# GRU recurrence followed by an expert-choice mixture-of-experts feed-forward layer

A Trainium2 kernel in raw Bass, and a series of changes to it. Each change is traced through the code, then its result is given.

A loop of `T` steps runs the GRU: TensorE accumulates gate products in the `gates` banks, ScalarE applies tanh, and VectorE forms the new state, while expert and router matmuls fill in from `FIRST` on. VectorE, with ScalarE for the exponential, turns the router logits into softmax scores `Sc`, one expert to a group of partitions, and splits them into 16-bit halves `upper` and `lower`. A search of 7 upper and 8 lower rounds finds each expert's threshold: VectorE counts two candidates, ScalarE counts the third with a Sign pass, TensorE sums the counts per expert into `log_ps`, and VectorE moves the threshold. Ties at the threshold are ranked with a scan, the chosen scores become weights through a matmul, and `add_x` combines expert output, weight and `x` before the store. Order between engines, and between dependent VectorE instructions, comes from explicit semaphores such as `cnt_own`, `cnt_act`, `cnt_all`, `cand_ready` and `soft`.

## The inputs

The reference program's inputs, by name, type and shape:

~~~text
x: float32 [16, 256, 512]
cond_2048: float32 [16, 512]
L0_cond_W_ih: float32 [512, 1536]
L0_cond_W_hh: float32 [512, 1536]
L0_cond_b_ih: float32 [1536]
L0_cond_b_hh: float32 [1536]
L0_ffn_router_w: float32 [512, 16]
L0_ffn_router_b: float32 [16]
L0_ffn_expert_w: float32 [512, 512]
L0_ffn_expert_b: float32 [512]
~~~

## The kernel

This version passes the check below. Parts that the changes do not touch are left out, as marked.

~~~python
import concourse.bass as bass
from concourse import mybir
from contextlib import ExitStack
def gru_expert_choice_kernel(nc, x, cond, w_ih, w_hh, b_ih, b_hh, router_w, router_b, expert_w, expert_b, out):
    F32, F16, BF16, U16 = mybir.dt.float32, mybir.dt.float16, mybir.dt.bfloat16, mybir.dt.uint16
    ALU = mybir.AluOpType
    ACT = mybir.ActivationFunctionType
    AX = mybir.AxisListType
    B, T, D = x.shape
    NE = router_w.shape[1]
    P = 128
    Q = 32
    J = P // Q
    K = D // P
    KH = K // 2
    G = 3
    S = Q // B
    TT = P // B
    NT = T // TT
    NB = T // S
    CAP = (B * T) // NE
    NG = 4
    NI = P // NE
    QUAD = 4
    SEG = B * NG
    HC = KH * Q
    IN, R_, Z_, HN = 0, HC, 2 * HC, 3 * HC
    GC = 4 * HC
    PAIRS = 3
    GROUP = 2 * S
    GROUPS = T // GROUP
    UPPER_ROUNDS, LOWER_ROUNDS = 14 // 2, 16 // 2
    XS = 16
    SOFT_AT, EXP_AT = [4, 5, 6, 12, 13, 14, 15], 7
    PAD = P
    IN_LOOP = 12
    UNITS = K * 4
    FIRST = 18
    PORTIONS = [4, 3, 3, 3, 3]
    TURN = GROUP * len(PORTIONS)
    BANKS = 6
    LAST_UNITS, SOFTMAX_UNITS, ROUND_UNITS = [3, 6, 6, 6], 21, 10
    BEYOND_UNITS, TIE_UNITS = [[7, 5], [7, 4]], 8
    EVACUATED = 9
    IN_PSUM = IN_LOOP + EVACUATED
    PSUM_PLACES = [0, 1, 2, 3, 4, 7, 12, 16, 21, 26, 31]
    stored_tiles, psum_tiles = iter(range(IN_PSUM)), iter(range(IN_PSUM, NT))
    OUT_ORDER = [next(psum_tiles if i in PSUM_PLACES else stored_tiles) for i in range(NT)]
    QUARTERS = [2, 3, 0, 1]
    FAR = 8192.0
    SCALE = 2.0 ** 64
    BY_TOKEN = "p (b g t) -> p b g t"
    FFN_LOADS = (3 + NI + K) * 16
    X_DMAS = J * S * 16
    x_blocks = x.rearrange("b (n r j) (k i c) -> n i r b (j k) c", j=J, r=S, k=K, i=J)
    x_rows = x.rearrange("b (n t) d -> n b t d", t=TT)
    out_rows = out.rearrange("b (n t) d -> n b t d", t=TT)
    ctx = ExitStack()
    with ctx:
        def sb(name, shape, dt=F32):
            return ctx.enter_context(nc.sbuf_tensor(name, shape, dt))
        def pb(name, shape):
            return ctx.enter_context(nc.psum_tensor(name, shape, F32))
        def sem(name):
            return ctx.enter_context(nc.semaphore(name))
# ... lines 66 to 70 left out
        br = sb("br", [P, 1])
        bias = sb("bias", [P, 2, GC])
        zeros = sb("zeros", [P, SEG])
        zeros16 = sb("zeros16", [P, D], BF16)
# ... lines 75 to 91 left out
        def tile(n):
            return tok[:, PAD + n * D:PAD + (n + 1) * D]
# ... lines 94 to 96 left out
        ident = tile(NT - 4)[:, 0:P]
        ones = tile(NT - 4)[0:1, P:P + Q]
        bih, bhh = (tok[0:1, PAD + n * D:PAD + (n + G) * D].rearrange("p (g c) -> p g c", g=G) for n in (NT - 8, NT - 12))
        xs = sb("xs", [P, XS, D])
        def xs_tile(n):
            late = n - XS
            if late < 0:
                return xs[:, n, :]
            if late < K * G:
                return whh[:, late // G, late % G, :]
            return w_sums[:, :, :, :, :].rearrange("p s k g c -> p (s k g c)")[:, (late - K * G) * D:(late - K * G + 1) * D]
        free = [wih[:, c // G, c % G, :] for c in range(G * K)]
        chosen, side, tie, prefix, rank = (free[c] for c in range(5))
        columns_of_wih = wih[:, :, :, :].rearrange("p k g c -> p (k g c)")
        no_prefix = columns_of_wih[:, (1 + G) * D - 1:(1 + G) * D]
        prefix_ends = columns_of_wih[:, (1 + G) * D + TT - 1:(2 + G) * D:TT]
        prefix_starts = columns_of_wih[:, (1 + G) * D - 1:(2 + G) * D - 1:TT]
        lower = free[7].bitcast(U16)[:, 0:D]
        junk = [free[9].bitcast(U16)[:, 0:D], free[10].bitcast(U16)[:, 0:D], free[11].bitcast(U16)[:, 0:D], free[8].bitcast(U16)[:, 0:D]]
        scores_by_expert = sb("scores_by_expert", [P, D])
        Sc = scores_by_expert[:, :]
        upper_bits = sb("upper_bits", [P, D], U16)
        upper = upper_bits[:, :]
        by_token_scores = sb("by_token_scores", [P, P])
        scores = by_token_scores[:, :].rearrange("p (n e) -> p n e", e=NE)
        same_expert = sb("same_expert", [P, P], F16)
        before = sb("before", [P, P], F16)
        group_of = sb("group_of", [P, NI])
        row = sb("row", [P, P // NE])
        row_inv = sb("row_inv", [P, P // NE])
        thr_upper = sb("thr_upper", [P, 1])
        thr_lower = sb("thr_lower", [P, 1])
        thr = sb("thr", [P, 1])
        target = sb("target", [P, 3])
        cand = sb("cand", [P, 3])
        steps = sb("steps", [P, 2, 6])
        base = sb("base", [P, 3])
        thr_away = sb("thr_away", [P, 1])
        beyond = sb("beyond", [P, 1])
        edge = sb("edge", [P, 1])
        cnt = sb("cnt", [P, 3], F16)
        cnt_beyond = sb("cnt_beyond", [P, 2], F16)
        reached = sb("reached", [P, 3])
        n_reached = sb("n_reached", [P, 1])
        need_base = sb("need_base", [P, 1])
        need = sb("need", [P, 1])
        R = sb("R", [P, SEG], F16)
        others = sb("others", [P, 1 + SEG])
        scan_b = sb("scan_b", [P, SEG])
        fit = sb("fit", [P, SEG])
        weight = sb("weight", [P, NG, NI])
        gates = [[pb(f"gates{pair}{a}", [P, D]) for a in range(2)] for pair in range(PAIRS)]
        ffn_ps = pb("ffn_ps", [P, D])
        log_ps = pb("log_ps", [P, NG, P])
        ffn_ring = [gates[2][0], gates[2][1], gates[0][0], gates[0][1], ffn_ps, gates[1][0]]
        cnt_ps = log_ps[:, 0, 0:3]
        R_total_ps = gates[1][1][:, 0:SEG]
        R_before_ps = gates[1][1][:, SEG:2 * SEG]
        weight_ps = gates[1][1][:, 2 * SEG:2 * SEG + NG * NI]
        cnt_beyond_ps = [gates[1][1][:, 2 * SEG + NG * NI:2 * SEG + NG * NI + 1], log_ps[:, 0, 3:4]]
        def bank(n):
            return ffn_ps if n < IN_LOOP else ffn_ring[(n - IN_LOOP) % BANKS]
        wih_loaded = [sem(f"wih_loaded{kc}") for kc in range(K)]
        whh_loaded = [sem(f"whh_loaded{kc}") for kc in range(K)]
        b_loaded = sem("b_loaded")
        ffn_w_loaded = sem("ffn_w_loaded")
        start_zeroed = sem("start_zeroed")
        ones_ready = sem("ones_ready")
        ident_ready = sem("ident_ready")
        zeros16_ready = sem("zeros16_ready")
        pad_cleared = sem("pad_cleared")
        wih_turned = sem("wih_turned")
# ... lines 169 to 211 left out
        log_done = sem("log_done")
        soft = sem("soft")
        log_taken = sem("log_taken")
        soft_exp = sem("soft_exp")
        shifted = sem("shifted")
        cand_ready = sem("cand_ready")
        cnt_own = sem("cnt_own")
        cnt_all = sem("cnt_all")
        thr_moved = sem("thr_moved")
        thr_turned = sem("thr_turned")
        key_ready = sem("key_ready")
        beyond_ready = sem("beyond_ready")
        cnt_act = sem("cnt_act")
        reached_ready = sem("reached_ready")
        R_ready = sem("R_ready")
        R_summed = sem("R_summed")
        edge_ready = sem("edge_ready")
        side_ready = sem("side_ready")
        chosen_ready = sem("chosen_ready")
        weight_done = sem("weight_done")
        xs_loaded = [sem(f"xs_loaded{p}") for p in range(4)]
        out_ready = sem("out_ready")
        stored = sem("stored")
        ctx.enter_context(nc.allow_low_precision(reason="whole numbers of at most D, exact in float16"))
        block = ctx.enter_context(nc.Block())
        @block.sync
        def _(sp):
            def load_x(n):
                for i in range(J):
                    for r in range(S):
                        rows = slice(Q * i + B * r, Q * i + B * (r + 1))
                        sp.dma_start(x_in[rows, n % 2, :].rearrange("p (jk c) -> p jk c", c=Q),
                                     x_blocks[n, i, r]).then_inc(x_loaded[n % 2], 16)
# ... lines 245 to 261 left out
            def load_xs(n):
                sp.dma_start(xs_tile(n), x_rows[n]).then_inc(xs_loaded[n // 8], 16)
# ... lines 264 to 274 left out
            for n in range(XS, NT):
                if n > XS:
                    sp.wait_ge(cnt_all, n - XS)
                load_xs(n)
            for i in range(0, NT, 2):
# ... lines 280 to 285 left out
            def then_step(ins):
                nonlocal step
                step += 1
                ins.then_inc(masks_step, 1)
                pool.wait_ge(masks_step, step)
            def fill(out_, columns, p):
                return nc.gpsimd.affine_select(out=out_, in_=out_, pattern=[*[[0, c] for c in columns], [-1, NE]],
                                               compare_op=ALU.not_equal, fill=1.0, base=-p, channel_multiplier=1)
# ... lines 294 to 316 left out
        def _(act):
            act.dma_start(bih[:, 0, :], b_ih.rearrange("(o g c) -> o g c", o=1, g=G)[:, 2]).then_inc(b_loaded, 16)
            act.dma_start(bih[:, 1:, :], b_ih.rearrange("(o g c) -> o g c", o=1, g=G)[:, 0:2]).then_inc(b_loaded, 16)
            act.dma_start(bhh, b_hh.rearrange("(o g c) -> o g c", o=1, g=G)).then_inc(b_loaded, 16)
            act.dma_start(h0, cond).then_inc(h0_loaded, 16)
            act.wait_ge(start_zeroed, 1)
            nc.scalar.activation(warm[:, 1:2], warm[:, 0:1], ACT.Tanh)
            def preset_bank(ps, a):
                return nc.scalar.activation(ps[:, 0:GC], bias[:, a, :], ACT.Copy)
            def preset_hn(ps, a):
                return nc.scalar.activation(ps[:, HN:GC], bias[:, a, HN:GC], ACT.Copy)
            def begin_group(g):
                preset_hn(gates[2 * g % PAIRS][1], 1)
                preset_bank(gates[2 * g % PAIRS][0], 0).then_inc(first_preset, 1)
            def copy_p1(g):
                act.wait_ge(p1_done, g)
                first, second = gates[2 * g % PAIRS]
                nc.scalar.activation(second[:, IN:HN], first[:, IN:HN], ACT.Copy).then_inc(p1_copied, 1)
            def copy_p6(g):
                third, fourth = gates[(2 * g + 1) % PAIRS]
                if g == 1:
                    act.wait_ge(bias_turned, 1)
                preset_bank(fourth, 1).then_inc(fourth_preset, 1)
                preset_hn(third, 0)
                act.wait_ge(p6_done, g)
                nc.scalar.activation(third[:, IN:HN], gates[2 * g % PAIRS][1][:, IN:HN], ACT.Copy).then_inc(p6_copied, 1)
            def take_p5(g):
                act.wait_ge(p5_done, g)
                nc.scalar.activation(p5[:, :], gates[(2 * g + 1) % PAIRS][1][:, IN:HN], ACT.Copy).then_inc(p5_taken, 1)
            def take_p7(g):
                act.wait_ge(p7_done, g)
                nc.scalar.activation(p7[:, :], gates[(2 * g + 1) % PAIRS][0][:, IN:HN], ACT.Copy).then_inc(p7_taken, 1)
            def tanh_rz(t, a):
                act.wait_ge(gh_done[a], t + 1)
                nc.scalar.activation(th[a][:, :, :].rearrange("p g c -> p (g c)"), gates[t // S % PAIRS][a][:, R_:HN], ACT.Tanh,
                                     scale=0.5).then_inc(th_ready[a], 1)
            def tanh_n(t, a):
                act.wait_ge(v_ready[a], t + 1)
                nc.scalar.activation(n_t[a][:, :], v[a][:, :], ACT.Tanh).then_inc(n_ready[a], 1)
            def preset_ffn(n):
                earlier = [m for m in range(min(n, IN_PSUM)) if bank(m) is bank(n)]
                if earlier:
                    act.wait_ge(ffn_stored, earlier[-1] + 1)
                nc.scalar.activation(bank(n)[:, :], be[:, :], ACT.Copy).then_inc(ffn_preset, 1)
            def store_ffn(n):
                act.wait_ge(ffn_done, n + 1)
                act.wait_ge(log_done, n // QUAD + 1)
                nc.scalar.activation(tile(n), bank(n)[:, :], ACT.Copy).then_inc(ffn_stored, 1)
            def exp_scores(g):
                act.wait_ge(shifted, g + 1)
                nc.scalar.activation(scores, scores, ACT.Exp).then_inc(soft_exp, 1)
            act.wait_ge(bias_summed, 1)
            for a in range(2):
                nc.scalar.activation(bias[:, a, :], gates[0][a][:, 0:GC], ACT.Copy).then_inc(bias_ready, 1)
            act.wait_ge(bias_ready, 2)
            for a in range(2):
                preset_bank(gates[1][a], a).then_inc(preset[a], 1)
            act.wait_ge(h0_ready, 1)
            begin_group(1)
            for t in range(T):
# ... lines 377 to 393 left out
                if t == FIRST - GROUP:
                    act.wait_ge(ffn_w_loaded, FFN_LOADS)
                    preset_ffn(0)
                n, portion = divmod(t - FIRST + GROUP, TURN)
# ... lines 398 to 404 left out
                    preset_ffn(IN_LOOP + 2)
                    preset_ffn(IN_LOOP + 3)
                    store_ffn(IN_LOOP - 1)
                    preset_ffn(IN_LOOP + 4)
            preset_ffn(IN_LOOP + 5)
            exp_scores(NG - 1)
            def count_third(r, key):
                act.wait_ge(cand_ready, r)
                nc.scalar.activation(junk[2], key, ACT.Sign, bias=cand[:, 2:3],
                                     accum_out=cnt[:, 2:3]).then_inc(cnt_act, 1)
            def count_beyond(half, key):
                act.wait_ge(beyond_ready, half + 1)
                nc.scalar.activation(junk[3], key, ACT.Sign, bias=beyond[:, :],
                                     accum_out=cnt_beyond[:, half:half + 1]).then_inc(cnt_act, 1)
            for r in range(1, UPPER_ROUNDS + LOWER_ROUNDS + 1):
                if r == 1:
                    act.wait_ge(key_ready, NG)
                if r == UPPER_ROUNDS + 1:
                    count_beyond(0, upper)
                    act.wait_ge(key_ready, NG + 1)
                count_third(r, upper if r <= UPPER_ROUNDS else lower)
                if r % 2:
                    store_ffn(IN_LOOP + r // 2)
                else:
                    preset_ffn(IN_LOOP + BANKS + r // 2 - 1)
            act.wait_ge(edge_ready, 1)
            nc.scalar.activation(side.rearrange(BY_TOKEN, b=B, g=NG), Sc.rearrange("p (g b t) -> p b g t", g=NG, b=B), ACT.Sign,
                                 bias=edge[:, :], scale=SCALE).then_inc(side_ready, 1)
            count_beyond(1, lower)
            preset_ffn(IN_LOOP + EVACUATED + BANKS - 2)
            store_ffn(IN_PSUM - 1)
            preset_ffn(IN_PSUM + BANKS - 1)
            for i in range(NT):
                if OUT_ORDER[i] >= IN_PSUM and OUT_ORDER[i] + BANKS < NT:
                    act.wait_ge(out_ready, i + 1)
                    preset_ffn(OUT_ORDER[i] + BANKS)
                if i % 2:
                    act.wait_ge(out_ready, i + 1)
                    act.dma_start(out_rows[OUT_ORDER[i]], tile(OUT_ORDER[i])).then_inc(stored, 16)
        @block.tensor
        def _(pe):
            def by_tile(w, kc, a):
                return w[:, kc, 0:G, a * HC * J:(a + 1) * HC * J].rearrange("p g (k j c) -> p j g k c", j=J, c=Q)
            def project(q, a, kc):
                for j in range(J):
                    mm = nc.tensor.matmul(gates[q][a][Q * j:Q * (j + 1), IN:HN].rearrange("b (g k c) -> b g k c", g=G, k=KH),
                                          xT[:, 0, kc, Q * q:Q * (q + 1)], by_tile(wih, kc, a)[:, j],
                                          start=False, stop=(kc == K - 1), skip_group_check=True)
                return mm
            def product(ps, rows, columns):
                for k in range(KH):
                    for j in range(J):
                        mm = nc.tensor.matmul(ps[Q * j:Q * (j + 1), IN:HN].rearrange("b (g k c) -> b g k c", g=G, k=KH),
                                              rows(k), columns(k, j), start=False, stop=(k == KH - 1), skip_group_check=True)
                return mm
            def part(half, a):
                return lambda k, j: by_tile(wih, half * KH + k, a)[:, j]
            def t3(k, j):
                return wih[:, 0:G, G, k * HC * J:(k + 1) * HC * J].rearrange("p g (k j c) -> p j g k c", j=J, c=Q)[:, j]
            def w_sum(i):
                return lambda k, j: w_sums[:, i, k, :, :].rearrange("p g (k j c) -> p j g k c", j=J, c=Q)[:, j]
            def x_part(g, block, half):
                n, first = g // 2, (g % 2 * 2 + block) * Q
                return lambda k: xT[:, n % 2, half * KH + k, first:first + Q]
            def x_sum(g, i):
                return lambda k: xS[:, g // 2 % 2, i - 1, k, g % 2, :]
# ... lines 471 to 535 left out
            def expert(units, widest=1):
                nonlocal unit
                last = min(unit + units, NT * UNITS)
                while unit < last:
                    n, kc, quarter = unit // UNITS, unit % UNITS // 4, unit % 4
                    width = widest if quarter == 0 and unit + widest <= last else 1
                    unit += width
                    cols = slice(quarter * P, (quarter + width) * P)
                    if kc == 0 and quarter == 0:
                        pe.wait_ge(ffn_preset, n + 1)
                    for j in range(J):
                        mm = nc.tensor.matmul(bank(n)[Q * j:Q * (j + 1), cols], tile(n)[:, kc * P + Q * j:kc * P + Q * (j + 1)],
                                              we[:, kc, cols], start=False, stop=(kc == K - 1), skip_group_check=True)
                    if kc == K - 1 and quarter + width == 4:
                        mm.then_inc(ffn_done, 1)
            def router(quad):
                g, hi = quad // 2, quad % 2
                if hi == 0 and g:
                    pe.wait_ge(log_taken, g)
                for kc in range(K):
                    if quad == NT // QUAD - 1 and kc % KH == 0:
                        pe.wait_ge(h_ready[kc // KH], T)
                    for j in range(J):
                        mm = nc.tensor.matmul(log_ps[Q * j:Q * (j + 1), g, :], wr[:, hi, kc, :],
                                              tile(quad * QUAD + j)[:, kc * P:(kc + 1) * P],
                                              start=False, stop=(kc == K - 1), skip_group_check=True)
                mm.then_inc(log_done, 1)
            def set_bits(ps):
                for j in range(J):
                    mm = nc.tensor.matmul(ps[Q * j:Q * (j + 1), :], zeros16[:, 0:Q], zeros16[:, :], start=True, stop=True,
                                          skip_group_check=True)
                return mm
# ... lines 568 to 618 left out
            expert(SOFTMAX_UNITS)
            def sum_by_expert(ps, of, mask=same_expert):
                for j in range(J):
                    mm = nc.tensor.matmul(ps[Q * j:Q * (j + 1), :], mask[:, Q * j:Q * (j + 1)], of,
                                          start=True, stop=True, skip_group_check=True)
                return mm
            def sum_counts(r, third):
                pe.wait_ge(cnt_act, third)
                pe.wait_ge(cnt_own, r)
                sum_by_expert(cnt_ps, cnt[:, :]).then_inc(cnt_all, 1)
            def sum_beyond(half, counted):
                expert(BEYOND_UNITS[half][0], widest=4)
                pe.wait_ge(cnt_act, counted)
                sum_by_expert(cnt_beyond_ps[half], cnt_beyond[:, half:half + 1]).then_inc(cnt_all, 1)
                expert(BEYOND_UNITS[half][1], widest=4)
            pe.wait_ge(masks_ready, 1)
            for r in range(1, UPPER_ROUNDS):
                sum_counts(r, r)
                expert(ROUND_UNITS, widest=4)
            sum_counts(UPPER_ROUNDS, UPPER_ROUNDS)
            sum_beyond(0, UPPER_ROUNDS + 1)
            for r in range(UPPER_ROUNDS + 1, UPPER_ROUNDS + LOWER_ROUNDS):
                sum_counts(r, r + 1)
                expert(ROUND_UNITS, widest=4)
            sum_counts(UPPER_ROUNDS + LOWER_ROUNDS, UPPER_ROUNDS + LOWER_ROUNDS + 1)
            sum_beyond(1, UPPER_ROUNDS + LOWER_ROUNDS + 2)
            pe.wait_ge(R_ready, 1)
            sum_by_expert(R_total_ps, R[:, :])
            sum_by_expert(R_before_ps, R[:, :], before).then_inc(R_summed, 1)
            expert(TIE_UNITS, widest=4)
            for i, g in enumerate(QUARTERS):
                pe.wait_ge(chosen_ready, i + 1)
                for j in range(J):
                    mm = nc.tensor.matmul(weight_ps[Q * j:Q * (j + 1), g * NI:(g + 1) * NI], chosen[:, g * P + Q * j:g * P + Q * (j + 1)],
                                          group_of[:, :], start=True, stop=True, skip_group_check=True)
                mm.then_inc(weight_done, 1)
            expert(NT * UNITS, widest=4)
        @block.vector
        def _(dve):
            V = nc.vector
# ... lines 659 to 662 left out
            def turn_x(n, k):
                if k == 0:
                    dve.wait_ge(x_loaded[n % 2], (n + 1) // 2 * X_DMAS)
                V.transpose(xT[:, n % 2, k, :].rearrange("p (r j b) -> p j r b", r=S, j=J),
                            x_in[:, n % 2, :].rearrange("p (j k c) -> p k j c", j=J, k=K)[:, k]).then_inc(xT_ready, 1)
            def sum_x(n, i):
                by_part = xT[:, n % 2, :, :].rearrange("p (half k) (g block q) -> p half block k g q", half=2, g=2, block=2)
                a11, a21, a12, a22 = (by_part[:, half, block] for half in range(2) for block in range(2))
                s1, s2 = (xS[:, n % 2, c] for c in range(2))
                in0, in1, op = {1: (a21, a22, ALU.add), 2: (s1, a11, ALU.subtract), 3: (a11, a21, ALU.subtract),
                                4: (a12, s2, ALU.subtract)}[i]
                if i == 1:
                    dve.wait_ge(xT_ready, (n + 1) * K)
                if i == 2 or i == 4:
                    dve.wait_ge(xS_ready, n * 4 + i // 2)
                V.tensor_tensor(xS[:, n % 2, i - 1], in0, in1, op).then_inc(xS_ready, 1)
            def add_p5(g):
                dve.wait_ge(p5_taken, g)
                second = gates[2 * g % PAIRS][1]
                V.tensor_tensor(second[:, IN:HN], second[:, IN:HN], p5[:, :], ALU.add).then_inc(p5_added, 1)
            def add_p7(g):
                dve.wait_ge(p7_taken, g)
                fourth = gates[(2 * g + 1) % PAIRS][1]
                V.tensor_tensor(fourth[:, IN:HN], fourth[:, IN:HN], p7[:, :], ALU.add).then_inc(p7_added, 1)
            dve.wait_ge(x_first_turned, 1)
            for k in range(K):
                V.tensor_copy(xT[:, 0, k, :].rearrange("p (t b) -> p b t", t=TT),
                              ffn_ps[:, k * P:(k + 1) * P].rearrange("p (b t) -> p b t", b=B)).then_inc(xT_ready, 1)
            dve.wait_ge(h0_turned, 1)
            V.tensor_copy(h0_t, gates[2][0][:, 0:K * B]).then_inc(h0_ready, 1)
            dve.wait_ge(h0_ready, 1)
            V.tensor_scalar(half_h[:, :, :], h0_t.rearrange("p (k b) -> p k b", k=K), 0.5, None, ALU.mult).then_inc(half_h_ready, 1)
            for kc in range(K):
                dve.wait_ge(wih_loaded[kc], 16)
# ... lines 697 to 704 left out
            dve.wait_ge(w_summed, 1)
            V.tensor_tensor(w_sums[:, 0], T3, b11, ALU.add).then_inc(w_summed, 1)
            dve.wait_ge(w_summed, 2)
            V.tensor_tensor(w_sums[:, 1], b21, w_sums[:, 0], ALU.subtract).then_inc(w_summed, 1)
# ... lines 709 to 712 left out
            dve.wait_ge(first_preset, 1)
            V.tensor_tensor(bias[:, 1, IN:HN], bias[:, 1, IN:HN], bias[:, 0, IN:HN], ALU.subtract).then_inc(bias_turned, 1)
            def step(t):
                s = t % S
# ... lines 717 to 720 left out
                def take_r(a):
                    dve.wait_ge(th_ready[a], t + 1)
                    V.scalar_tensor_tensor(u[a][:, :], th[a][:, 0, :], 1.0, ps[a][:, HN:GC], ALU.add, ALU.mult).then_inc(u_ready[a], 1)
                def add_in(a):
                    dve.wait_ge(u_ready[a], t + 1)
                    V.scalar_tensor_tensor(v[a][:, :], u[a][:, :], 0.5, ps[a][:, IN:R_], ALU.mult, ALU.add).then_inc(v_ready[a], 1)
                def turn_z(a):
                    V.transpose(zT[a][:, :, :].rearrange("p k q -> p (k q)"), th[a][:, 1, :]).then_inc(zT_ready[a], 1)
                def take_z(a):
                    dve.wait_ge(zT_ready[a], t + 1)
                    dve.wait_ge(half_h_ready, t + 1)
                    V.scalar_tensor_tensor(z_h[a][:, :, :], zT[a][:, :, rows], 1.0, half_h[:, chunks[a], :], ALU.add, ALU.mult)
                def turn_n(a):
                    dve.wait_ge(n_ready[a], t + 1)
                    V.transpose(nT[a][:, :, :].rearrange("p k q -> p (k q)"), n_t[a][:, :]).then_inc(nT_ready[a], 1)
                def take_n(a):
                    dve.wait_ge(nT_ready[a], t + 1)
                    V.scalar_tensor_tensor(new_n[a][:, :, :], zT[a][:, :, rows], 1.0, nT[a][:, :, rows],
                                           ALU.subtract, ALU.mult).then_inc(new_n_ready[a], 1)
                def new_state(a):
                    dve.wait_ge(new_n_ready[a], t + 1)
                    V.scalar_tensor_tensor(by_chunk[:, chunks[a]], new_n[a][:, :, :], -0.5, z_h[a][:, :, :],
                                           ALU.mult, ALU.add).then_inc(h_ready[a], 1)
                take_r(0)
                add_in(0)
# ... lines 746 to 758 left out
                if t + 1 < T:
                    V.tensor_scalar(half_h[:, :, :], by_chunk, 0.5, None, ALU.mult).then_inc(half_h_ready, 1)
            chain = 0
            def mark(ins):
                nonlocal chain
                chain += 1
                ins.then_inc(soft, 1)
                return chain
            def link(ins):
                mark(ins)
                dve.wait_ge(soft, chain)
            def soften(g, i):
                cols = slice(g * P, (g + 1) * P)
                def by_row(of):
                    return of[:, :].unsqueeze(2).broadcast_to([P, P // NE, NE])
                if chain:
                    dve.wait_ge(soft, chain)
                if i == 0:
                    dve.wait_ge(log_done, 2 * g + 2)
                    V.transpose(by_token_scores[:, :], log_ps[:, g, :]).then_inc(log_taken, 1)
                if i == 1:
                    dve.wait_ge(log_taken, g + 1)
# ... lines 781 to 790 left out
                if i == 6:
                    link(V.transpose(Sc[:, cols], by_token_scores[:, :]))
                    V.tensor_copy(upper[:, cols], S_halves[:, cols, 1]).then_inc(key_ready, 1)
            S_halves = Sc.bitcast(U16).rearrange("p (n two) -> p n two", two=2)
            def start_search(thr_part, rounds):
                V.memset(thr_part[:, :], 0.0)
                for c in range(3):
                    unit = float(1 << 2 * rounds - 2)
                    V.memset(steps[:, 0, c:c + 1], (unit, 2 * unit, -3 * unit)[c])
                    V.memset(steps[:, 0, 3 + c:4 + c], (unit, unit, -unit)[c])
                    last = V.memset(cand[:, c:c + 1], (unit, 2 * unit, 0.5 - 3 * unit)[c])
                last.then_inc(cand_ready, 1)
# ... lines 803 to 805 left out
            for t in range(T):
                n, tt = t // TT, t % TT
                step(t)
                if t == 2 * TT:
                    dve.wait_ge(ffn_w_loaded, FFN_LOADS)
                    V.tensor_scalar(log_ps[:, :, :], log_ps[:, :, :], br[:, 0:1], None, ALU.add).then_inc(log_biased, 1)
                at = tt - 2 if n == 0 else tt
                if n + 1 < NT and 0 <= at < 2:
# ... lines 814 to 828 left out
            for i in range(len(SOFT_AT)):
                soften(NG - 1, i)
            dve.wait_ge(key_ready, NG)
            def count(key):
                for c in range(2):
                    last = V.tensor_scalar(junk[c], key, cand[:, c:c + 1], None, ALU.is_ge, ALU.add,
                                           accum_out=cnt[:, c:c + 1])
                last.then_inc(cnt_own, 1)
            def prepare(thr_part, new, moved):
                V.tensor_scalar(thr_away[:, :], thr_part[:, :], -1.0, 0.5, ALU.mult, ALU.add).then_inc(thr_turned, 1)
                V.tensor_scalar(steps[:, 1 - new, :], steps[:, new, :], 0.25, None, ALU.mult)
                V.scalar_tensor_tensor(base[:, 0:2], steps[:, new, 0:2], 0.25, thr_part[:, :].broadcast_to([P, 2]),
                                       ALU.mult, ALU.add)
                dve.wait_ge(thr_turned, moved + 1)
                V.scalar_tensor_tensor(base[:, 2:3], steps[:, new, 2:3], 0.25, thr_away[:, :], ALU.mult, ALU.add)
            def reach(r, moved):
                dve.wait_ge(cnt_all, r)
                V.scalar_tensor_tensor(reached[:, :], cnt_ps[:, 0:3], 1.0, target[:, :], ALU.mult, ALU.is_ge,
                                       accum_out=n_reached[:, :]).then_inc(reached_ready, 1)
                dve.wait_ge(reached_ready, moved + 1)
            def move(out_, thr_part, last_steps):
                V.scalar_tensor_tensor(out_, steps[:, last_steps, 3:4], n_reached[:, :], thr_part[:, :],
                                       ALU.mult, ALU.add).then_inc(thr_moved, 1)
            def refine(r, moved, thr_part, key, new, turned):
                reach(r, moved)
                V.scalar_tensor_tensor(cand[:, :], steps[:, 1 - new, 3:6], n_reached[:, :],
                                       base[:, :], ALU.mult, ALU.add).then_inc(cand_ready, 1)
                move(thr_part[:, :], thr_part, 1 - new)
                dve.wait_ge(cand_ready, moved + 2)
                count(key)
                dve.wait_ge(thr_moved, moved + 1)
                prepare(thr_part, new, turned)
# ... lines 861 to 865 left out
            def move_beyond(last_steps):
                V.scalar_tensor_tensor(beyond[:, :], steps[:, last_steps, 5:6], n_reached[:, :], beyond[:, :],
                                       ALU.mult, ALU.add).then_inc(beyond_ready, 1)
            def start_beyond(turned):
                dve.wait_ge(thr_turned, turned)
                link(V.tensor_scalar(beyond[:, :], thr_away[:, :], -1.0, None, ALU.add))
            start_beyond(UPPER_ROUNDS)
            reach(UPPER_ROUNDS, UPPER_ROUNDS - 1)
            move(thr_upper[:, :], thr_upper, 0)
            move_beyond(0)
            dve.wait_ge(thr_moved, UPPER_ROUNDS)
            V.scalar_tensor_tensor(lower, upper, thr_upper[:, :], S_halves[:, :, 0], ALU.is_equal, ALU.mult)\
                .then_inc(key_ready, 1)
            V.tensor_copy(thr[:, :].bitcast(U16)[:, 1:2], thr_upper[:, :])
            dve.wait_ge(beyond_ready, 1)
            start_search(thr_lower, LOWER_ROUNDS)
            V.memset(no_prefix, 0.0)
            V.memset(others[:, 0:1], 0.0)
            dve.wait_ge(cand_ready, UPPER_ROUNDS + 1)
            dve.wait_ge(key_ready, NG + 1)
            count(lower)
            N = float(B * T)
            dve.wait_ge(cnt_all, UPPER_ROUNDS + 1)
            above_half = cnt_beyond_ps[0]
            V.tensor_scalar(target[:, 0:2], above_half.broadcast_to([P, 2]), -0.5, CAP - 0.5 * N, ALU.mult, ALU.add)
            V.tensor_scalar(target[:, 2:3], above_half, -1.0, 2 * CAP - 2 * N, ALU.mult, ALU.add)
            target_set = mark(V.tensor_scalar(need_base[:, :], above_half, -0.5, CAP - N, ALU.mult, ALU.add))
            prepare(thr_lower, 0, UPPER_ROUNDS)
            dve.wait_ge(soft, target_set)
            LOW = UPPER_ROUNDS + 2
            with dve.Fori(0, (LOWER_ROUNDS - 1) // 2) as q:
                refine(q * 2 + LOW, q * 2 + UPPER_ROUNDS, thr_lower, lower, 1, q * 2 + UPPER_ROUNDS + 1)
                refine(q * 2 + LOW + 1, q * 2 + UPPER_ROUNDS + 1, thr_lower, lower, 0, q * 2 + UPPER_ROUNDS + 2)
            ALL_ROUNDS = UPPER_ROUNDS + LOWER_ROUNDS
            refine(ALL_ROUNDS, ALL_ROUNDS - 2, thr_lower, lower, 1, ALL_ROUNDS - 1)
            start_beyond(ALL_ROUNDS)
            reach(ALL_ROUNDS + 1, ALL_ROUNDS - 1)
            move(thr[:, :].bitcast(U16)[:, 0:1], thr_lower, 1)
            move_beyond(1)
            dve.wait_ge(thr_moved, ALL_ROUNDS)
            V.tensor_scalar(edge[:, :], thr[:, :], -SCALE, None, ALU.mult).then_inc(edge_ready, 1)
            S_by_token = Sc.rearrange("p (g b t) -> p b g t", g=NG, b=B)
            link(V.tensor_scalar(tie.rearrange(BY_TOKEN, b=B, g=NG), S_by_token, thr[:, :], None, ALU.is_equal))
            link(V.tensor_tensor_scan(prefix, tie, zeros16[:, :], 0.0, ALU.add, ALU.add))
            V.tensor_tensor(R[:, :], prefix_ends, prefix_starts, ALU.subtract).then_inc(R_ready, 1)
            dve.wait_ge(side_ready, 1)
            mark(V.scalar_tensor_tensor(rank, side, -FAR, prefix, ALU.mult, ALU.add))
            dve.wait_ge(cnt_all, ALL_ROUNDS + 2)
            mark(V.tensor_scalar(need[:, :], cnt_beyond_ps[1], -0.5, need_base[:, :], ALU.mult, ALU.add))
            for p in range(4):
                dve.wait_ge(xs_loaded[p], 8 * 16)
            dve.wait_ge(R_ready, 1)
            dve.wait_ge(R_summed, 1)
            link(V.tensor_tensor(others[:, 1:], R_total_ps, R[:, :], ALU.subtract))
            link(V.tensor_tensor_scan(scan_b[:, :], zeros[:, :], others[:, 0:SEG], need[:, 0:1], ALU.add, ALU.subtract))
            link(V.tensor_tensor(fit[:, :], scan_b[:, :], R_before_ps, ALU.subtract))
            fits = prefix.rearrange(BY_TOKEN, b=B, g=NG)
            ranks = rank.rearrange(BY_TOKEN, b=B, g=NG)
            fit_by_token = fit[:, :].rearrange("p (b g) -> p b g", b=B)
            fits_set = {}
            def compare(g):
                fits_set[g] = mark(V.tensor_tensor(fits[:, :, g], ranks[:, :, g],
                                                   fit_by_token[:, :, g].unsqueeze(2).broadcast_to([P, B, TT]), ALU.is_le))
            def choose(g):
                dve.wait_ge(soft, fits_set[g])
                cols = slice(g * P, (g + 1) * P)
                V.tensor_tensor(chosen[:, cols].rearrange("p (b t) -> p b t", b=B),
                                Sc[:, cols].rearrange("p (b t) -> p b t", b=B), fits[:, :, g],
                                ALU.mult).then_inc(chosen_ready, 1)
            def take_weights(places):
                dve.wait_ge(weight_done, places.stop)
                g = min(QUARTERS[places])
                link(V.tensor_copy(weight[:, g:g + 2, :], weight_ps.rearrange("p (g i) -> p g i", g=NG)[:, g:g + 2, :]))
            def add_x(i):
                n = OUT_ORDER[i]
                if n < IN_PSUM:
                    dve.wait_ge(ffn_stored, n + 1)
                else:
                    dve.wait_ge(ffn_done, n + 1)
                g, column = n // 8, 2 * (n % QUAD) + n // QUAD % 2
                V.scalar_tensor_tensor(tile(n), tile(n) if n < IN_PSUM else bank(n)[:, :], weight[:, g, column:column + 1],
                                       xs_tile(n),
                                       ALU.mult, ALU.add).then_inc(out_ready, 1)
            compare(QUARTERS[0])
            compare(QUARTERS[1])
# ... lines 951 to 962 left out
_INS = ["x", "cond_2048", "L0_cond_W_ih", "L0_cond_W_hh", "L0_cond_b_ih", "L0_cond_b_hh", "L0_ffn_router_w",
        "L0_ffn_router_b", "L0_ffn_expert_w", "L0_ffn_expert_b"]
def kernel(**inputs):
# ... lines 966 to 971 left out
    for name in _INS:
        a = _np.ascontiguousarray(inputs[name])
        arrays[f"in_{name}"] = a
        args.append(nc.dram_tensor(f"in_{name}", a.shape, _mybir.dt.from_np(a.dtype), kind="ExternalInput").ap())
    shape = inputs["x"].shape
    args.append(nc.dram_tensor("out", shape, _mybir.dt.from_np(_np.dtype("float32")), kind="ExternalOutput").ap())
# ... lines 978 to 981 left out
~~~

## The check

Each version is built for the chip and then run in the instruction-level simulator with its race detector on. The run must end, and the outputs must be finite and agree with the reference within bounds. A version can fail by a data race (a PSUM bank conflict among them), a semaphore race, a deadlock, NaN or inf, wrong values, a read of memory that it has not written, or a refusal by the build. The simulator fills memory that was never written with NaN and refuses most reads of bytes that still belong to an earlier tile.

## Change 1, to the kernel above

~~~diff
--- before.py
+++ after.py
@@ -48,8 +48,6 @@
     OUT_ORDER = [next(psum_tiles if i in PSUM_PLACES else stored_tiles) for i in range(NT)]
     QUARTERS = [2, 3, 0, 1]
     FAR = 8192.0
-    SCALE = 2.0 ** 64
-    BY_TOKEN = "p (b g t) -> p b g t"
     FFN_LOADS = (3 + NI + K) * 16
     X_DMAS = J * S * 16
     x_blocks = x.rearrange("b (n r j) (k i c) -> n i r b (j k) c", j=J, r=S, k=K, i=J)
@@ -106,7 +104,7 @@
                 return whh[:, late // G, late % G, :]
             return w_sums[:, :, :, :, :].rearrange("p s k g c -> p (s k g c)")[:, (late - K * G) * D:(late - K * G + 1) * D]
         free = [wih[:, c // G, c % G, :] for c in range(G * K)]
-        chosen, side, tie, prefix, rank = (free[c] for c in range(5))
+        chosen, above, tie, prefix, rank = (free[c] for c in range(5))
         columns_of_wih = wih[:, :, :, :].rearrange("p k g c -> p (k g c)")
         no_prefix = columns_of_wih[:, (1 + G) * D - 1:(1 + G) * D]
         prefix_ends = columns_of_wih[:, (1 + G) * D + TT - 1:(2 + G) * D:TT]
@@ -133,7 +131,6 @@
         base = sb("base", [P, 3])
         thr_away = sb("thr_away", [P, 1])
         beyond = sb("beyond", [P, 1])
-        edge = sb("edge", [P, 1])
         cnt = sb("cnt", [P, 3], F16)
         cnt_beyond = sb("cnt_beyond", [P, 2], F16)
         reached = sb("reached", [P, 3])
@@ -225,8 +222,6 @@
         reached_ready = sem("reached_ready")
         R_ready = sem("R_ready")
         R_summed = sem("R_summed")
-        edge_ready = sem("edge_ready")
-        side_ready = sem("side_ready")
         chosen_ready = sem("chosen_ready")
         weight_done = sem("weight_done")
         xs_loaded = [sem(f"xs_loaded{p}") for p in range(4)]
@@ -427,9 +422,6 @@
                     store_ffn(IN_LOOP + r // 2)
                 else:
                     preset_ffn(IN_LOOP + BANKS + r // 2 - 1)
-            act.wait_ge(edge_ready, 1)
-            nc.scalar.activation(side.rearrange(BY_TOKEN, b=B, g=NG), Sc.rearrange("p (g b t) -> p b g t", g=NG, b=B), ACT.Sign,
-                                 bias=edge[:, :], scale=SCALE).then_inc(side_ready, 1)
             count_beyond(1, lower)
             preset_ffn(IN_LOOP + EVACUATED + BANKS - 2)
             store_ffn(IN_PSUM - 1)
@@ -884,14 +876,13 @@
             dve.wait_ge(cand_ready, UPPER_ROUNDS + 1)
             dve.wait_ge(key_ready, NG + 1)
             count(lower)
+            prepare(thr_lower, 0, UPPER_ROUNDS)
             N = float(B * T)
             dve.wait_ge(cnt_all, UPPER_ROUNDS + 1)
             above_half = cnt_beyond_ps[0]
             V.tensor_scalar(target[:, 0:2], above_half.broadcast_to([P, 2]), -0.5, CAP - 0.5 * N, ALU.mult, ALU.add)
             V.tensor_scalar(target[:, 2:3], above_half, -1.0, 2 * CAP - 2 * N, ALU.mult, ALU.add)
-            target_set = mark(V.tensor_scalar(need_base[:, :], above_half, -0.5, CAP - N, ALU.mult, ALU.add))
-            prepare(thr_lower, 0, UPPER_ROUNDS)
-            dve.wait_ge(soft, target_set)
+            V.tensor_scalar(need_base[:, :], above_half, -0.5, CAP - N + FAR, ALU.mult, ALU.add)
             LOW = UPPER_ROUNDS + 2
             with dve.Fori(0, (LOWER_ROUNDS - 1) // 2) as q:
                 refine(q * 2 + LOW, q * 2 + UPPER_ROUNDS, thr_lower, lower, 1, q * 2 + UPPER_ROUNDS + 1)
@@ -903,13 +894,12 @@
             move(thr[:, :].bitcast(U16)[:, 0:1], thr_lower, 1)
             move_beyond(1)
             dve.wait_ge(thr_moved, ALL_ROUNDS)
-            V.tensor_scalar(edge[:, :], thr[:, :], -SCALE, None, ALU.mult).then_inc(edge_ready, 1)
+            by_token = "p (b g t) -> p b g t"
             S_by_token = Sc.rearrange("p (g b t) -> p b g t", g=NG, b=B)
-            link(V.tensor_scalar(tie.rearrange(BY_TOKEN, b=B, g=NG), S_by_token, thr[:, :], None, ALU.is_equal))
+            link(V.tensor_scalar(tie.rearrange(by_token, b=B, g=NG), S_by_token, thr[:, :], None, ALU.is_equal))
             link(V.tensor_tensor_scan(prefix, tie, zeros16[:, :], 0.0, ALU.add, ALU.add))
             V.tensor_tensor(R[:, :], prefix_ends, prefix_starts, ALU.subtract).then_inc(R_ready, 1)
-            dve.wait_ge(side_ready, 1)
-            mark(V.scalar_tensor_tensor(rank, side, -FAR, prefix, ALU.mult, ALU.add))
+            mark(V.scalar_tensor_tensor(rank, tie, FAR, prefix, ALU.mult, ALU.add))
             dve.wait_ge(cnt_all, ALL_ROUNDS + 2)
             mark(V.tensor_scalar(need[:, :], cnt_beyond_ps[1], -0.5, need_base[:, :], ALU.mult, ALU.add))
             for p in range(4):
@@ -919,8 +909,9 @@
             link(V.tensor_tensor(others[:, 1:], R_total_ps, R[:, :], ALU.subtract))
             link(V.tensor_tensor_scan(scan_b[:, :], zeros[:, :], others[:, 0:SEG], need[:, 0:1], ALU.add, ALU.subtract))
             link(V.tensor_tensor(fit[:, :], scan_b[:, :], R_before_ps, ALU.subtract))
-            fits = prefix.rearrange(BY_TOKEN, b=B, g=NG)
-            ranks = rank.rearrange(BY_TOKEN, b=B, g=NG)
+            mark(V.scalar_tensor_tensor(above, Sc, thr[:, :], Sc, ALU.is_ge, ALU.mult))
+            fits = prefix.rearrange(by_token, b=B, g=NG)
+            ranks = rank.rearrange(by_token, b=B, g=NG)
             fit_by_token = fit[:, :].rearrange("p (b g) -> p b g", b=B)
             fits_set = {}
             def compare(g):
@@ -930,7 +921,7 @@
                 dve.wait_ge(soft, fits_set[g])
                 cols = slice(g * P, (g + 1) * P)
                 V.tensor_tensor(chosen[:, cols].rearrange("p (b t) -> p b t", b=B),
-                                Sc[:, cols].rearrange("p (b t) -> p b t", b=B), fits[:, :, g],
+                                above[:, cols].rearrange("p (b t) -> p b t", b=B), fits[:, :, g],
                                 ALU.mult).then_inc(chosen_ready, 1)
             def take_weights(places):
                 dve.wait_ge(weight_done, places.stop)
~~~

The change drops the Sign pass into `side`, ranks with `tie` and `FAR`, chooses from a masked `above`, and moves `prepare(thr_lower, 0, UPPER_ROUNDS)` ahead of the `target` writes, without the `target_set` wait. Two things are to be checked: whether the `target` writes are complete when `reach` first reads them in the lower search, and whether `rank` against `fit` admits exactly the right tokens.

`count(lower)` posts the eighth `cnt_own`. `prepare` follows, and its `dve.wait_ge(thr_turned, moved + 1)` covers VectorE only through the `thr_away` write. After `dve.wait_ge(cnt_all, UPPER_ROUNDS + 1)`, for 8, come two writes of `target` and one of `need_base`, none with an increment. `reach` is next, behind `cnt_all` >= `LOW`, 9. That increment comes from `sum_counts(r, r + 1)` with r = 8, which needs `cnt_own` 8 and `cnt_act` 9; `count_third` posts the latter after `cand_ready` 8 from `start_search`. The VectorE posts behind these all precede the `target` writes, so no wait orders `reach` behind them.

The Trainium skill's VectorE page wants a semaphore for a same-engine read after write. It also measured that one intervening instruction removes the stale read, and the `need_base` write intervenes, so a chip may show no harm; the detector still counts a data race on `target`.

`rank` and `need_base` both carry `FAR` for a tie, which therefore cancels, any other `rank` is a bare `prefix`, far under `fit`, and `above` zeroes scores under `thr`. The second place holds.

Verdict: it fails with a data race.

Result: the version failed with a data race.

~~~text
RaceCondition: Single-core race (core 0)
READ(target) without proper synchronization with prior op WRITE(target) which is DVE instruction #4366, but this READ is only synchronized with DVE instructions through #4362.
Prior Instruction I-26865 : DVE TensorScalarPtr wait:S[cnt_all]>=8 out=[dt.float32@target_set:[[3, 128], [1, 2]]] in=[dt.float32@gates11_set+160:[[512, 128], [0, 2]], -0.5, -1792] op0=AluOpType.mult reverse0=False op1=AluOpType.add reverse1=False apply_transpose=False is_tensor_scalar_addr=False is_scalar_tensor_tensor=False is_tensor_tensor_scan=False negate_second_output=False 
[cut]
~~~

## Change 2, to the kernel above

~~~diff
--- before.py
+++ after.py
@@ -48,8 +48,6 @@
     OUT_ORDER = [next(psum_tiles if i in PSUM_PLACES else stored_tiles) for i in range(NT)]
     QUARTERS = [2, 3, 0, 1]
     FAR = 8192.0
-    SCALE = 2.0 ** 64
-    BY_TOKEN = "p (b g t) -> p b g t"
     FFN_LOADS = (3 + NI + K) * 16
     X_DMAS = J * S * 16
     x_blocks = x.rearrange("b (n r j) (k i c) -> n i r b (j k) c", j=J, r=S, k=K, i=J)
@@ -106,7 +104,7 @@
                 return whh[:, late // G, late % G, :]
             return w_sums[:, :, :, :, :].rearrange("p s k g c -> p (s k g c)")[:, (late - K * G) * D:(late - K * G + 1) * D]
         free = [wih[:, c // G, c % G, :] for c in range(G * K)]
-        chosen, side, tie, prefix, rank = (free[c] for c in range(5))
+        chosen, above, tie, prefix, rank = (free[c] for c in range(5))
         columns_of_wih = wih[:, :, :, :].rearrange("p k g c -> p (k g c)")
         no_prefix = columns_of_wih[:, (1 + G) * D - 1:(1 + G) * D]
         prefix_ends = columns_of_wih[:, (1 + G) * D + TT - 1:(2 + G) * D:TT]
@@ -133,7 +131,6 @@
         base = sb("base", [P, 3])
         thr_away = sb("thr_away", [P, 1])
         beyond = sb("beyond", [P, 1])
-        edge = sb("edge", [P, 1])
         cnt = sb("cnt", [P, 3], F16)
         cnt_beyond = sb("cnt_beyond", [P, 2], F16)
         reached = sb("reached", [P, 3])
@@ -225,8 +222,6 @@
         reached_ready = sem("reached_ready")
         R_ready = sem("R_ready")
         R_summed = sem("R_summed")
-        edge_ready = sem("edge_ready")
-        side_ready = sem("side_ready")
         chosen_ready = sem("chosen_ready")
         weight_done = sem("weight_done")
         xs_loaded = [sem(f"xs_loaded{p}") for p in range(4)]
@@ -427,9 +422,6 @@
                     store_ffn(IN_LOOP + r // 2)
                 else:
                     preset_ffn(IN_LOOP + BANKS + r // 2 - 1)
-            act.wait_ge(edge_ready, 1)
-            nc.scalar.activation(side.rearrange(BY_TOKEN, b=B, g=NG), Sc.rearrange("p (g b t) -> p b g t", g=NG, b=B), ACT.Sign,
-                                 bias=edge[:, :], scale=SCALE).then_inc(side_ready, 1)
             count_beyond(1, lower)
             preset_ffn(IN_LOOP + EVACUATED + BANKS - 2)
             store_ffn(IN_PSUM - 1)
@@ -889,7 +881,7 @@
             above_half = cnt_beyond_ps[0]
             V.tensor_scalar(target[:, 0:2], above_half.broadcast_to([P, 2]), -0.5, CAP - 0.5 * N, ALU.mult, ALU.add)
             V.tensor_scalar(target[:, 2:3], above_half, -1.0, 2 * CAP - 2 * N, ALU.mult, ALU.add)
-            target_set = mark(V.tensor_scalar(need_base[:, :], above_half, -0.5, CAP - N, ALU.mult, ALU.add))
+            target_set = mark(V.tensor_scalar(need_base[:, :], above_half, -0.5, CAP - N + FAR, ALU.mult, ALU.add))
             prepare(thr_lower, 0, UPPER_ROUNDS)
             dve.wait_ge(soft, target_set)
             LOW = UPPER_ROUNDS + 2
@@ -903,13 +895,12 @@
             move(thr[:, :].bitcast(U16)[:, 0:1], thr_lower, 1)
             move_beyond(1)
             dve.wait_ge(thr_moved, ALL_ROUNDS)
-            V.tensor_scalar(edge[:, :], thr[:, :], -SCALE, None, ALU.mult).then_inc(edge_ready, 1)
+            by_token = "p (b g t) -> p b g t"
             S_by_token = Sc.rearrange("p (g b t) -> p b g t", g=NG, b=B)
-            link(V.tensor_scalar(tie.rearrange(BY_TOKEN, b=B, g=NG), S_by_token, thr[:, :], None, ALU.is_equal))
+            link(V.tensor_scalar(tie.rearrange(by_token, b=B, g=NG), S_by_token, thr[:, :], None, ALU.is_equal))
             link(V.tensor_tensor_scan(prefix, tie, zeros16[:, :], 0.0, ALU.add, ALU.add))
             V.tensor_tensor(R[:, :], prefix_ends, prefix_starts, ALU.subtract).then_inc(R_ready, 1)
-            dve.wait_ge(side_ready, 1)
-            mark(V.scalar_tensor_tensor(rank, side, -FAR, prefix, ALU.mult, ALU.add))
+            mark(V.scalar_tensor_tensor(rank, tie, FAR, prefix, ALU.mult, ALU.add))
             dve.wait_ge(cnt_all, ALL_ROUNDS + 2)
             mark(V.tensor_scalar(need[:, :], cnt_beyond_ps[1], -0.5, need_base[:, :], ALU.mult, ALU.add))
             for p in range(4):
@@ -919,8 +910,9 @@
             link(V.tensor_tensor(others[:, 1:], R_total_ps, R[:, :], ALU.subtract))
             link(V.tensor_tensor_scan(scan_b[:, :], zeros[:, :], others[:, 0:SEG], need[:, 0:1], ALU.add, ALU.subtract))
             link(V.tensor_tensor(fit[:, :], scan_b[:, :], R_before_ps, ALU.subtract))
-            fits = prefix.rearrange(BY_TOKEN, b=B, g=NG)
-            ranks = rank.rearrange(BY_TOKEN, b=B, g=NG)
+            mark(V.scalar_tensor_tensor(above, Sc, thr[:, :], Sc, ALU.is_ge, ALU.mult))
+            fits = prefix.rearrange(by_token, b=B, g=NG)
+            ranks = rank.rearrange(by_token, b=B, g=NG)
             fit_by_token = fit[:, :].rearrange("p (b g) -> p b g", b=B)
             fits_set = {}
             def compare(g):
@@ -930,7 +922,7 @@
                 dve.wait_ge(soft, fits_set[g])
                 cols = slice(g * P, (g + 1) * P)
                 V.tensor_tensor(chosen[:, cols].rearrange("p (b t) -> p b t", b=B),
-                                Sc[:, cols].rearrange("p (b t) -> p b t", b=B), fits[:, :, g],
+                                above[:, cols].rearrange("p (b t) -> p b t", b=B), fits[:, :, g],
                                 ALU.mult).then_inc(chosen_ready, 1)
             def take_weights(places):
                 dve.wait_ge(weight_done, places.stop)
~~~

The change removes the ScalarE Sign pass into `side`, builds `rank` from `tie` and `FAR`, adds `FAR` to `need_base`, and multiplies by a thresholded `above` instead of `Sc`. Two things are to be checked: whether `rank` against `fit` admits every token over `thr` and only the needed ties, and whether `above` is complete before `choose` reads it.

`R` has `SEG` = 4B columns, taken every `TT` = 128/B from `prefix`, so D is 512; four `xs_loaded` of eight tiles make 4096 tokens. Each Sign sum is 2a − 4096 for a tokens beyond, so two factors of −0.5 and `CAP - N + FAR` leave `need` = `FAR` + `CAP` − (tokens over `thr`). A tie has `rank` = `FAR` + `prefix`; `FAR` cancels against `fit`, leaving the tie count alone. Any other token has `rank` = `prefix` <= 512. The search leaves fewer than `CAP` tokens over `thr`, and `fit` subtracts at most 4096 ties, so `fit` is over 4096 and the token passes. `above` is zero for scores under `thr`, so their product is zero.

`link` on `fit` waits until `soft` reaches `chain`, say c. `mark` on `above` makes c + 1, `compare(QUARTERS[0])` c + 2, `compare(QUARTERS[1])` c + 3. `choose` waits for `fits_set[g]`, c + 2 or more. VectorE is a strict FIFO, so that value includes the increment of `above`, whose one instruction writes all 512 columns.

Verdict: it passes the check.

Result: the version passed the check.

## Change 3, on top of change 2

~~~diff
--- before.py
+++ after.py
@@ -110,7 +110,7 @@
         prefix_ends = columns_of_wih[:, (1 + G) * D + TT - 1:(2 + G) * D:TT]
         prefix_starts = columns_of_wih[:, (1 + G) * D - 1:(2 + G) * D - 1:TT]
         lower = free[7].bitcast(U16)[:, 0:D]
-        junk = [free[9].bitcast(U16)[:, 0:D], free[10].bitcast(U16)[:, 0:D], free[11].bitcast(U16)[:, 0:D], free[8].bitcast(U16)[:, 0:D]]
+        junk = [free[9].bitcast(U16)[:, 0:D], free[10].bitcast(U16)[:, 0:D], free[11].bitcast(U16)[:, 0:D]]
         scores_by_expert = sb("scores_by_expert", [P, D])
         Sc = scores_by_expert[:, :]
         upper_bits = sb("upper_bits", [P, D], U16)
@@ -147,10 +147,10 @@
         log_ps = pb("log_ps", [P, NG, P])
         ffn_ring = [gates[2][0], gates[2][1], gates[0][0], gates[0][1], ffn_ps, gates[1][0]]
         cnt_ps = log_ps[:, 0, 0:3]
+        cnt_beyond_ps = log_ps[:, 0, 3:5]
         R_total_ps = gates[1][1][:, 0:SEG]
         R_before_ps = gates[1][1][:, SEG:2 * SEG]
         weight_ps = gates[1][1][:, 2 * SEG:2 * SEG + NG * NI]
-        cnt_beyond_ps = [gates[1][1][:, 2 * SEG + NG * NI:2 * SEG + NG * NI + 1], log_ps[:, 0, 3:4]]
         def bank(n):
             return ffn_ps if n < IN_LOOP else ffn_ring[(n - IN_LOOP) % BANKS]
         wih_loaded = [sem(f"wih_loaded{kc}") for kc in range(K)]
@@ -409,7 +409,7 @@
                                      accum_out=cnt[:, 2:3]).then_inc(cnt_act, 1)
             def count_beyond(half, key):
                 act.wait_ge(beyond_ready, half + 1)
-                nc.scalar.activation(junk[3], key, ACT.Sign, bias=beyond[:, :],
+                nc.scalar.activation(junk[2], key, ACT.Sign, bias=beyond[:, :],
                                      accum_out=cnt_beyond[:, half:half + 1]).then_inc(cnt_act, 1)
             for r in range(1, UPPER_ROUNDS + LOWER_ROUNDS + 1):
                 if r == 1:
@@ -621,7 +621,7 @@
             def sum_beyond(half, counted):
                 expert(BEYOND_UNITS[half][0], widest=4)
                 pe.wait_ge(cnt_act, counted)
-                sum_by_expert(cnt_beyond_ps[half], cnt_beyond[:, half:half + 1]).then_inc(cnt_all, 1)
+                sum_by_expert(cnt_beyond_ps[:, half:half + 1], cnt_beyond[:, half:half + 1]).then_inc(cnt_all, 1)
                 expert(BEYOND_UNITS[half][1], widest=4)
             pe.wait_ge(masks_ready, 1)
             for r in range(1, UPPER_ROUNDS):
@@ -876,14 +876,13 @@
             dve.wait_ge(cand_ready, UPPER_ROUNDS + 1)
             dve.wait_ge(key_ready, NG + 1)
             count(lower)
+            prepare(thr_lower, 0, UPPER_ROUNDS)
             N = float(B * T)
             dve.wait_ge(cnt_all, UPPER_ROUNDS + 1)
-            above_half = cnt_beyond_ps[0]
+            above_half = cnt_beyond_ps[:, 0:1]
             V.tensor_scalar(target[:, 0:2], above_half.broadcast_to([P, 2]), -0.5, CAP - 0.5 * N, ALU.mult, ALU.add)
             V.tensor_scalar(target[:, 2:3], above_half, -1.0, 2 * CAP - 2 * N, ALU.mult, ALU.add)
-            target_set = mark(V.tensor_scalar(need_base[:, :], above_half, -0.5, CAP - N + FAR, ALU.mult, ALU.add))
-            prepare(thr_lower, 0, UPPER_ROUNDS)
-            dve.wait_ge(soft, target_set)
+            V.tensor_scalar(need_base[:, :], above_half, -0.5, CAP - N + FAR, ALU.mult, ALU.add)
             LOW = UPPER_ROUNDS + 2
             with dve.Fori(0, (LOWER_ROUNDS - 1) // 2) as q:
                 refine(q * 2 + LOW, q * 2 + UPPER_ROUNDS, thr_lower, lower, 1, q * 2 + UPPER_ROUNDS + 1)
@@ -902,7 +901,7 @@
             V.tensor_tensor(R[:, :], prefix_ends, prefix_starts, ALU.subtract).then_inc(R_ready, 1)
             mark(V.scalar_tensor_tensor(rank, tie, FAR, prefix, ALU.mult, ALU.add))
             dve.wait_ge(cnt_all, ALL_ROUNDS + 2)
-            mark(V.tensor_scalar(need[:, :], cnt_beyond_ps[1], -0.5, need_base[:, :], ALU.mult, ALU.add))
+            mark(V.tensor_scalar(need[:, :], cnt_beyond_ps[:, 1:2], -0.5, need_base[:, :], ALU.mult, ALU.add))
             for p in range(4):
                 dve.wait_ge(xs_loaded[p], 8 * 16)
             dve.wait_ge(R_ready, 1)
~~~

The change puts both `cnt_beyond_ps` columns in `log_ps`, lets `count_beyond` write `junk[2]`, and runs `prepare` before the `target` writes without the `target_set` wait. Two things are to be checked: whether the `junk[2]` writes of `count_beyond` and `count_third` are ordered against each other, and whether the `target` writes are complete when `reach` first reads them in the lower search.

In round 8 ScalarE first issues `count_beyond(0, upper)`, which writes `junk[2]` and posts the eighth `cnt_act`. It then waits for `key_ready` >= `NG + 1` and, in `count_third`, for `cand_ready` >= 8, and writes `junk[2]` again. VectorE posts that `key_ready` with the `lower` write, after `thr_moved`, and the eighth `cand_ready` in `start_search`, after `beyond_ready`. Neither is behind a wait that needs the eighth `cnt_act`. ScalarE therefore holds nothing that shows its earlier write of `junk[2]` complete: a write after write without order. The counts leave through `accum_out` and `junk` takes only the signs, so a chip would lose no count; the detector refuses it.

The `target` writes carry no increment, and `reach` waits only for `cnt_all` >= 9, so that read is unordered too. `above_half` also now shares the `log_ps` bank with the `cnt_ps` matmuls. Both faults need `sum_counts(8, 9)`, which waits for `cnt_act` >= 9, posted by this very `count_third`. The data race on `junk[2]`, inside `wih`, comes first.

Verdict: it fails with a data race.

Result: the version failed with a data race.

~~~text
RaceCondition: Single-core race (core 0)
WRITE(wih) without proper synchronization with prior op WRITE(wih) which is Activation instruction #1586, but this WRITE is only synchronized with Activation instructions through #1584.
Prior Instruction I-3459 : ACT Activation wait:S[beyond_ready]>=1 out=[dt.uint16@wih_set+14336:[[16384, 128], [1, 512]], dt.float16@cnt_beyond_set:[[2, 128], [1, 1]]] in=[dt.uint16@upper_bits_set:[[512, 128], [1, 512]], dt.float32@beyond_set:[[1, 128], [1, 1]], 1, 0] func=ActivationFunctionType.Sign  update:S[cnt_act]++1
[cut]
~~~
